# A change to a kernel

A Trainium2 kernel in raw Bass. Each change is traced through the code before it is run; then its result is given, and at the end why.

## The inputs

From the reference program:

~~~python
kernel_name = 'mk_prb_d2_jaxref_r4_43e25d'
~~~

The reference program's inputs, by name, type and shape:

~~~text
L0_attn_x: float32 [2, 2048, 256]
L0_attn_norm1_w: float32 [256]
L0_attn_W_in: float32 [256, 1064]
L0_attn_conv_w: float32 [544, 3]
L0_attn_conv_b: float32 [544]
L0_attn_dt_bias: float32 [8]
L0_attn_A_log: float32 [8]
L0_attn_D: float32 [8]
L0_attn_norm_gate_w: float32 [512]
L0_attn_W_out: float32 [512, 256]
L0_attn_norm2_w: float32 [256]
L0_attn_mlp_w1: float32 [256, 1024]
L0_attn_mlp_b1: float32 [1024]
L0_attn_mlp_w2: float32 [1024, 256]
L0_attn_mlp_b2: float32 [256]
L0_ffn_Wq: float32 [256, 256]
L0_ffn_routers: float32 [255, 256]
L0_ffn_leaf_keys: float32 [256, 256]
L0_ffn_leaf_values: float32 [256, 256]
L0_ffn_Wout_w: float32 [256, 256]
L0_ffn_Wout_b: float32 [256]
L1_attn_in_proj_w: float32 [1156, 256]
L1_attn_conv_w: float32 [640, 1, 4]
L1_attn_conv_b: float32 [640]
L1_attn_dt_bias: float32 [4]
L1_attn_A_log: float32 [4]
L1_attn_D_param: float32 [4]
L1_attn_norm_w: float32 [512]
L1_attn_out_proj_w: float32 [256, 512]
L1_ffn_Wr: float32 [256, 8]
L1_ffn_W1: float32 [8, 256, 1024]
L1_ffn_b1: float32 [8, 1024]
L1_ffn_W2: float32 [8, 1024, 256]
L1_ffn_b2: float32 [8, 256]
~~~

## The kernel

This version passes the check below. Parts that the changes do not touch are left out, as marked.

~~~python
import concourse.bass as bass
from concourse import mybir
from contextlib import ExitStack
P = 128
D = 256
KD = D // P
DI = 512
T = 512
CH = 4
NB, SEQ = 2, 2048
NT = NB * SEQ
STEPS = NT // T
# ... lines 13 to 17 left out
LEAVES = 256
# ... lines 19 to 34 left out
    def __init__(self, sem, per, base=0):
        self.sem, self.per, self.base = sem, per, base
    def wait_ge(self, eng, step, n):
        value = step * self.per + n
        if isinstance(value, int) and value <= 0:
            return
        eng.wait_ge(self.sem, value + self.base if self.base else value)
def counted(signal, per):
    return Signal(signal.sem, per, signal.base + STEPS * signal.per)
class Chain:
    def __init__(self, sem, per, base=0):
# ... lines 46 to 83 left out
def program(nc, d, out):
    ctx = ExitStack()
    with ctx:
# ... lines 87 to 90 left out
        def sig(name, per=1):
            return Signal(sem(name), per)
# ... lines 93 to 97 left out
        flags = sb("flags", [P, STEPS + 1])
# ... lines 99 to 114 left out
        EW = sb("EW", [P, 2, 2 * KD * HID])
        w1 = EW[:, 0, 0:KD * HID].rearrange("p (k n) -> p k n", k=KD)
        w2 = EW[:, 0, KD * HID:].rearrange("p (k n) -> p k n", k=HB)
        wg = EW[:, 1, 0:KD * LEAVES].rearrange("p (k n) -> p k n", k=KD)
        wv = EW[:, 1, 512:1024].rearrange("p (k n) -> p k n", k=KD)
# ... lines 120 to 125 left out
        b2 = sb("b2", [P, 2, D])
# ... lines 127 to 139 left out
        xin = sb("xin", [P, CH, D])
        xp = sb("xp", [P, CH, D])
# ... lines 142 to 144 left out
        hT = sb("hT", [P, KD, T])
        xbuf = sb("xbuf", [P, 5, T + 4])
        u = sb("u", [P, 5, T])
        th = sb("th", [P, 2, T])
        Ct = sb("Ct", [64, T])
# ... lines 150 to 171 left out
        tg = sb("tg", [P, CH, LEAVES])
        lp = sb("lp", [P, 2, CH, LEAVES // 2])
        leaf = sb("leaf", [P, CH, LEAVES])
        lT = sb("lT", [P, KD, T])
        h2T = sb("h2T", [P, KD, T])
        xb = sb("xb", [P, CH, D])
        tt = sb("tt", [P, 2, T])
        am = sb("am", [P, HB, T])
# ... lines 180 to 185 left out
        nT = sb("nT", [P, KD, T])
# ... lines 187 to 203 left out
        xTh, xTl = (sb(n, [P, KD, T], fp32r) for n in ("xTh", "xTl"))
# ... lines 205 to 229 left out
        amh, aml = (sb(n, [P, 4, T], fp32r) for n in ("amh", "aml"))
        bank = [ctx.enter_context(nc.psum_tensor(f"bank{k}", [P, 512], fp32)) for k in range(8)]
        FRONT, BACK = bank[0:2], bank[2:4]
# ... lines 233 to 237 left out
        xnT_d = nc.dram_tensor("xnT_d", [STEPS, P, KD, T], fp32).ap()
        x1_d = nc.dram_tensor("x1_d", [NT, D], fp32).ap()
        rows_d = nc.dram_tensor("rows_d", [NT, ROW], fp32).ap()
        x_rows = d["L0_attn_x"].rearrange("b t d -> (b t) d")
        out_rows = out.rearrange("b t d -> (b t) d")
        x_loaded = sig("x_loaded", 16)
# ... lines 244 to 247 left out
        prepped = sem("prepped")
        fused_full = sem("fused_full")
        a_exp = sem("a_exp")
        pool_prep = sem("pool_prep")
# ... lines 252 to 260 left out
        for L in LAYERS:
            s, n = Signals(), L.name + "_"
            s.buffers = [(u, Ct, dtv, ex, hT, xin)] + ([] if L.tree else [
                (am[:, 0:5, :], am[0:64, 5, :], dtv1, ex1, h2T, xn)])
            s.at(0)
            s.f_full = [sig(n + f"front_full{k}", (len(L.front) if k < 2 else len(L.head)) // 2)
                        for k in range(2 if L.tree else 4)]
            s.seg_full = sig(n + "seg_full", CH * L.segs)
            s.intra_full = sig(n + "intra_full", CH)
            s.yo_full = sig(n + "yo_full", 2 * CH)
            s.cum_full, s.ex = sig(n + "cum_full"), sig(n + "decay_exps")
            s.g_full, s.gm = sig(n + "g_full", CH), sig(n + "g_masked", CH)
            s.v = sig(n + "dt_read")
            s.t1 = sig(n + "inter_read", CH)
            s.bs = sig(n + "b_rows_ready", CH)
            if L.tree:
                s.hT = sig(n + "hT_ready", 2)
            else:
                s.hT_loaded = [sig(n + f"hT_loaded{q}", 8) for q in range(2)]
                s.x_loaded = [sig(n + f"x_loaded{q}", 8) for q in range(2)]
            s.e_in, s.e_out = sig(n + "dt_exp_in"), sig(n + "dt_exp_out")
            s.a = sig(n + "decay_log_ready")
            s.r = sig(n + "log1p_ratio")
            s.w_end = sig(n + "dt_to_end_ready")
            s.xb = sig(n + "proj_ready", 10)
            s.halo = sig(n + "halo_kept", 5)
            s.u = sig(n + "conv_ready", 5)
            s.th = sig(n + "conv_tanh", 5)
            s.xc = sig(n + "conv_silu", 6)
            s.thz = sig(n + "z_tanh", CH)
            s.zs = sig(n + "z_silu", CH)
            s.R = sig(n + "decay_terms", CH)
            s.E = sig(n + "decays", CH * L.segs)
            s.M = sig(n + "mask_ready", CH * L.segs)
            s.xsb = sig(n + "x_rows_ready", CH)
            s.xdt = sig(n + "x_dt_ready", CH)
            s.xs = sig(n + "x_end_ready", CH)
            s.xd = sig(n + "x_D_ready", CH)
            s.S = sig(n + "state_ready", CH + 1)
            s.y0 = sig(n + "y_sum_ready", CH)
            s.yg = sig(n + "y_gated", CH)
            s.ssq = sig(n + "y_squares", CH)
            s.ry = sig(n + "y_rms", CH)
            s.yT = sig(n + "yT_ready", CH)
            s.x2 = sig(n + "mixed", CH)
            sets.append(s)
        mv_sig = sig("var_ready")
        rs_sig = sig("rstd_ready")
        xn_sig = sig("xn_ready", CH)
        h_sig = sig("h_ready", CH)
        kept_sig = sig("xn3_kept")
        gs_sig = sig("gate_scale_ready", 2)
        tg_sig = sig("gate_tanh", CH)
        leaf_sig = sig("leaves_ready")
        lT_sig = sig("leavesT_ready", 2)
        b_full = [sig(f"back_full{k}", len(LAYERS[0].back) // 2) for k in range(2)]
        sq2 = sig("x2_squares", CH)
        r2_sig = sig("x2_rms", 2)
        h2_sig = sig("h2_ready", CH)
        h2T_sig = sig("h2T_ready", 2)
        xb_sig = sig("residual_ready", CH)
        act2 = sig("up_tanh", 2 * HB)
        am_sig = sig("up_silu", HB)
        x1_sig = sig("x1_ready", CH)
        rt_sig = sig("router_read", 2)
        nve_sig = sig("next_var", CH)
        nrs_sig = sig("next_rstd", CH)
        xo_sig = sig("next_xn", CH)
        nT_sig = sig("next_xnT", 2)
        smx_sig = sig("router_shifted")
        sme_sig = sig("router_exp")
# ... lines 332 to 338 stand in the diff
        cnt_sig = sig("hits_counted", CH)
        ph0 = sem("first_count")
        rt_chain = sem("routing_steps")
        ge_ready, pre_full, idx_full, idx_ready = (sem(n) for n in ("above_ready", "prefix_full", "slots_full", "index_ready"))
        iotas = sem("iotas")
        ol_ready = sig("onehot_ready", TILES)
        ol_used = sig("onehot_used", TILES)
        UNITS = 2 * NE
        PAIRS = HB // 2
        gathered = [sig(f"gathered{q}", 64) for q in range(2)]
        scattered = [sig(f"scattered{q}", 64) for q in range(2)]
        xt_full = sig("tokensT_full", KD)
        xt_high, xt_low = sig("tokensT_high", KD), counted(h2_sig, KD)
        up_full = sig("e_up_full", HB)
        gelu_sig = sig("gelu_ready", HB)
        am_high, am_low = counted(nrs_sig, HB), counted(xo_sig, HB)
        down_full = sig("e_down_full", HB)
        gcol_sig = sig("gates_ready")
        ye_sig = sig("weighted_ready", 4)
        w1_loaded, w2_loaded = sig("w1_loaded", 16), sig("w2_loaded", 16)
        w1_high, w1_low = counted(act2, PAIRS), counted(am_sig, PAIRS)
        w2_high, w2_low = counted(x1_sig, PAIRS), counted(rt_sig, PAIRS)
        eb_loaded = counted(x_loaded, 32)
        bias_steps = counted(nve_sig, 4)
        def apart(eng):
            eng.sem_inc(places, 1)
        def front_use(L, name):
            if name in L.head:
                n = L.head.index(name)
                return 2 + n % 2, n // 2
            n = L.front.index(name)
            return n % 2, n // 2
        def back_use(name):
            n = LAYERS[0].back.index(name)
            return n % 2, n // 2
        def front_wait(eng, L, s, i, name):
            k, m = front_use(L, name)
            s.f_full[k].wait_ge(eng, i, m + 1)
            return bank[k]
        def back_wait(eng, b, name):
            k, m = back_use(name)
            b_full[k].wait_ge(eng, b, m + 1)
            return BACK[k]
        def front_reader(s, name):
            kind, n = name.rstrip("0123"), int(name[-1]) if name[-1].isdigit() else 0
            if kind == "hT":
                return s.hT, n + 1
            return {"dt": (s.v, 1), "gate": (tg_sig, 2 * n + 2),
                    "bc": (s.xb, 2), "x": (s.xb, 2 * (n + 2)), "z": (s.zs, n + 1), "xt": (s.xsb, n + 1),
                    "inter": (s.t1, n + 1), "state": (s.S, n + 2)}[kind]
        def back_reader(name):
            kind, n = name.rstrip("01234567"), int(name[-1])
            return {"h2T": (h2T_sig, n + 1), "lT": (lT_sig, n + 1), "up": (act2, 2 * n + 2),
                    "down": (x1_sig, n + 1), "nT": (nT_sig, n + 1), "rt": (rt_sig, n + 1)}[
                        "h2T" if name.startswith("h2T") else kind]
        def open_front(pe, L, s, i, name):
            uses = L.head if name in L.head else L.front
            n = uses.index(name)
            before, step = (uses[n - 2], i) if n >= 2 else (uses[n - 2], i - 1)
            signal, count = front_reader(s, before)
            signal.wait_ge(pe, step, count)
            return bank[front_use(L, name)[0]]
        def open_back(pe, b, name):
            use = LAYERS[0].back
            n = use.index(name)
            before, step = (use[n - 2], b) if n >= 2 else (use[n - 2], b - 1)
            signal, count = back_reader(before)
            signal.wait_ge(pe, step, count)
            return BACK[n % 2]
        def filled(ins, s, L, name):
            ins.then_inc(s.f_full[front_use(L, name)[0]].sem, 1)
        def back_filled(ins, name):
            ins.then_inc(b_full[back_use(name)[0]].sem, 1)
        def all_steps(eng, step):
            step(0, 0, True)
            step(1, 1, True)
            with eng.Fori(2, STEPS - 3, 2) as i:
                step(i, 0, True)
                step(i + 1, 1, True)
            step(STEPS - 2, 0, True)
            step(STEPS - 1, 1, False)
        block = ctx.enter_context(nc.Block())
        @block.sync
        def _(sp):
            def load(dst, src, s, n=16):
                sp.dma_start(dst, src).then_inc(s, 16)
            def rows(name, n):
# ... lines 426 to 434 stand in the diff
            square_load(wq, "wq", w_loaded)
            square_load(wrT, "routersT", w_loaded)
            square_load(lvT, "leafT", w_loaded)
            square_load(woT, "treeoutT", w_loaded)
            load(n1w[:, :], d["n1w"], w_loaded)
            load(b2[:, 0, :], rows("b2", D), w_loaded)
            load(b2[:, 1, :], rows("treeb", D), w_loaded)
            for L, w, s in zip(LAYERS, W, (w_loaded, w_rest)):
                n = L.name
                square_load(w["dt"][:, :, :], n + "_wdt", s)
                square_load(w["bc"][:, :, :], n + "_wbc", s)
                square_load(w["x"][:, :, :], n + "_wx", s)
                square_load(w["z"][:, :, :], n + "_wz", s)
                load(w["conv"][:, :, :], d[n + "_conv"], s)
                load(w["dtb"][:, :], rows(n + "_dtb", L.heads), s)
                load(w["A"][:, :], rows(n + "_alog", L.heads), s)
                load(w["D"][:, :], rows(n + "_D", L.heads), s)
                square_load(w["out"][:, :, :], n + "_wo", s)
                load(w["gn"][:, :], d[n + "_gn"], s)
                if L.tree:
                    square_load(w1, "w1", w_rest)
                    square_load(w2, "w2", w_rest)
                    load(n2w[:, :], d["n2w"], w_rest)
                    square_load(wr[:, :, :], "wr", w_rest)
                    load(b1[:, :], d["b1"], w_rest)
            def store_back(b):
                xo_sig.wait_ge(sp, b, CH)
                sp.dma_start(rows_d[bass.ts(b, T), 0:D].rearrange("(c p) d -> p c d", p=P),
                             xo[:, :, :]).then_inc(rows_stored.sem, 16)
                sp.dma_start(x1_d[bass.ds(T * b, T), :].rearrange("(c p) d -> p c d", p=P),
                             xb[:, :, :]).then_inc(x1_stored.sem, 16)
                nT_sig.wait_ge(sp, b, 2)
                sp.dma_start(xnT_d[b], nT[:, :, :]).then_inc(nT_stored.sem, 16)
# ... lines 468 to 479 stand in the diff
                sp.wait_ge(s.sem, 16 * STEPS)
            sp.wait_ge(phase, 4)
            sp.drain().then_inc(phase, 1)
            s = sets[1]
            def load_hT(i, q):
                front_wait(sp, LAYERS[1], s, i - 2, "z3")
                sp.dma_start(s.at(q).hT_buf[:, :, :], xnT_d[i]).then_inc(s.hT_loaded[q].sem, 16)
            def store_out(b, c):
                s.x2.wait_ge(sp, b, c + 1)
                sp.dma_start(out_rows[bass.ds(b * T + c * P, P), :], x2[:, c, :]).then_inc(out_stored[c].sem, 16)
            def load_x1(i, q):
                s.x2.wait_ge(sp, i - 1, 0)
                sp.dma_start(s.at(q).x_buf[:, :, :], x1_d[bass.ds(T * i, T), :].rearrange("(c p) d -> p c d", p=P)
                             ).then_inc(s.x_loaded[q].sem, 16)
            def load_w1(e):
                sp.dma_start(ws1, d["e_w1"][e].rearrange("(k p) n -> p k n", p=P)).then_inc(w1_loaded.sem, 16)
            def load_w2(e):
                sp.dma_start(ws2, d["e_w2"][e].rearrange("(k p) n -> p k n", p=P)).then_inc(w2_loaded.sem, 16)
            for q in range(2):
                load_hT(q, q)
                load_x1(q, q)
            load_w1(0)
            load_w2(0)
            def step1(i, q):
                for c in range(CH - 1):
                    store_out(i, c)
                load_hT(i + 2, q)
                store_out(i, CH - 1)
                load_x1(i + 2, q)
            step1(0, 0)
            step1(1, 1)
            with sp.Fori(2, STEPS - 3, 2) as i:
                step1(i, 0)
                step1(i + 1, 1)
            for i in (STEPS - 2, STEPS - 1):
                for c in range(CH):
                    store_out(i, c)
            for c in range(CH):
                out_stored[c].wait_ge(sp, STEPS, 0)
            sp.wait_ge(phase, 9)
            sp.drain().then_inc(phase, 1)
            sp.dma_start(eb1[:, :, :], d["e_b1"].rearrange("e p n -> p e n")).then_inc(eb_loaded.sem, 16)
            sp.dma_start(b2f, d["e_b2"]).then_inc(eb_loaded.sem, 16)
            for e in range(1, NE):
                w1_low.wait_ge(sp, e - 1, PAIRS)
                load_w1(e)
                w2_low.wait_ge(sp, e - 1, PAIRS)
                load_w2(e)
            for q in range(2):
                scattered[q].wait_ge(sp, NE, 0)
        pool0 = Chain(sem("pool_steps"), 23)
        poolb = Chain(sem("pool_back0"), 3)
        pool1 = pool0.after(7)
        poolb1 = poolb.after(1)
        poolh1 = Chain(sem("pool_head1"), 21)
        @block.gpsimd
        def _(pool):
            g = nc.gpsimd
            g.memset(ident[:, :], 0.0).then_inc(consts, 1)
            g.memset(triU[:, :], 1.0).then_inc(consts, 1)
            g.memset(strL[:, :], 1.0).then_inc(consts, 1)
            g.memset(ones[:, :], 1.0).then_inc(consts, 1)
            g.memset(flags[:, :], 1.0).then_inc(consts, 1)
            g.memset(nhalf[:, :], -0.5).then_inc(consts, 1)
            pool.wait_ge(consts, 6)
            g.affine_select(out=ident[:, :], in_=ident[:, :], compare_op=ALU.not_equal, fill=1.0, base=0,
# ... lines 546 to 550 left out
            for q in range(0, STEPS + 1, STEPS // NB):
                g.memset(flags[:, q:q + 1], 0.0).then_inc(consts, 1)
            def rstd(i):
                mv_sig.wait_ge(pool, i, 1)
                h_sig.wait_ge(pool, i, 0)
                g.tensor_tensor(rs[:, :], ve[:, :], nhalf[:, 0:8], ALU.pow).then_inc(rs_sig.sem, 1)
            def softplus(L, s, i, ch):
                n, w = CH * L.heads, W[LAYERS.index(L)]
                t = [dts[:, k, 0:n] for k in range(8)]
                def op(ins):
                    ch.put(ins)
                    ch.see(pool)
                    apart(pool)
                s.r.wait_ge(pool, i, 1)
                op(g.tensor_tensor(t[3], t[2], t[2], ALU.mult))
                op(g.tensor_scalar(t[4], t[3], 1.0 / 17, 1.0 / 15, ALU.mult, ALU.add))
                for k in (13, 11, 9, 7, 5, 3, 1):
                    op(g.tensor_tensor(t[4], t[4], t[3], ALU.mult))
                    op(g.tensor_scalar(t[4], t[4], 1.0 / k, None, ALU.add))
                op(g.tensor_tensor(t[5], t[4], t[2], ALU.mult))
                op(g.tensor_scalar(t[6], t[0], 0.0, 0.5, ALU.max, ALU.mult))
                op(g.tensor_tensor(t[5], t[5], t[6], ALU.add))
                s.seg_full.wait_ge(pool, i + 1 - L.lag, 0)
                s.xdt.wait_ge(pool, i + 1 - L.lag, 0)
                apart(pool)
                op(g.tensor_scalar(s.dtv_buf[:, 0, 0:n], t[5], 2.0, None, ALU.mult))
                op(g.tensor_tensor(t[7].rearrange("p (c h) -> p c h", c=CH),
                                   s.dtv_buf[:, 0, 0:n].rearrange("p (c h) -> p c h", c=CH),
                                   w["A"][:, :].unsqueeze(1).to_broadcast([P, CH, L.heads]), ALU.mult))
                g.tensor_scalar(s.dtv_buf[:, 1, 0:n], t[7], LIM, None, ALU.max).then_inc(s.a.sem, 1)
            def terms(L, s, i, c, ch):
                s.a.wait_ge(pool, i, 1)
                s.seg_full.wait_ge(pool, i, c * L.segs)
                nh = L.heads
                v = R[:, 0:nh * P].rearrange("p (h t) -> p h t", h=nh)
                a = s.dtv_buf[:, 1, c * nh:(c + 1) * nh].unsqueeze(2).to_broadcast([P, nh, P])
                g.tensor_tensor(v, triU[:, :].unsqueeze(1).to_broadcast([P, nh, P]), a,
                                ALU.mult).then_inc(s.R.sem, 1)
            def xrows(L, s, i, c):
                nh, hp, q = L.heads, L.hp, c % 2
                s.xsb.wait_ge(pool, i, c + 1)
                s.w_end.wait_ge(pool, i, 1)
                if c >= 2:
                    front_wait(pool, L, s, i, f"state{c-2}")
                else:
                    front_wait(pool, L, s, i - 1, f"state{c+2}")
                x3 = Xsb[:, q, :].rearrange("p (h e) -> p h e", h=nh)
                g.tensor_tensor(Xs[:, q, :].rearrange("p (h e) -> p h e", h=nh), x3,
                                s.dtv_buf[:, 2, c * nh:(c + 1) * nh].unsqueeze(2).to_broadcast([P, nh, hp]),
                                ALU.mult).then_inc(s.xs.sem, 1)
                g.tensor_tensor(XD[:, q, :].rearrange("p (h e) -> p h e", h=nh), x3,
                                W[LAYERS.index(L)]["D"][:, :].unsqueeze(2).to_broadcast([P, nh, hp]),
                                ALU.mult).then_inc(s.xd.sem, 1)
            def gated(L, s, i, c, ch):
                q = c % 2
                s.y0.wait_ge(pool, i, c + 1)
                s.xd.wait_ge(pool, i, c + 1)
                ch.put(g.tensor_tensor(yb[:, q, :], yb[:, q, :], XD[:, q, :], ALU.add))
                ch.see(pool)
                s.zs.wait_ge(pool, i, c + 1)
                g.tensor_tensor(yb[:, q, :], yb[:, q, :], zs[:, q, :], ALU.mult).then_inc(s.yg.sem, 1)
            def y_rms(L, s, i, c, ch):
                s.ssq.wait_ge(pool, i, c + 1)
                s.x2.wait_ge(pool, i, c - 3)
                apart(pool)
                ch.put(g.tensor_scalar(ry[:, c:c + 1], ssq[:, c:c + 1], 1.0 / DI, 1e-5, ALU.mult, ALU.add))
                ch.see(pool)
                g.tensor_tensor(ry[:, c:c + 1], ry[:, c:c + 1], nhalf[:, 0:1], ALU.pow).then_inc(s.ry.sem, 1)
            def back_sum(b):
# ... lines 620 to 625 stand in the diff
                sq2.wait_ge(pool, b, last)
                h2_sig.wait_ge(pool, b, 0)
                part = slice(CH + first, CH + last)
                apart(pool)
                ch.put(g.tensor_scalar(ry[:, part], ssq[:, part], 1.0 / D, 1e-6, ALU.mult, ALU.add))
                ch.see(pool)
                g.tensor_tensor(ry[:, part], ry[:, part], nhalf[:, 0:last - first], ALU.pow).then_inc(r2_sig.sem, 1)
            def tree(i, ch):
                tg_sig.wait_ge(pool, i, CH)
                apart(pool)
                ch.put(g.tensor_scalar(tg[:, :, :], tg[:, :, :], 0.5, 0.5, ALU.mult, ALU.add))
                ch.see(pool)
                n = 1
                src = None
                while n < LEAVES:
                    last = 2 * n == LEAVES
                    dst = (leaf[:, :, :] if last else lp[:, (n.bit_length()) % 2, :, 0:2 * n]
                           ).rearrange("p c (n two) -> p c n two", two=2)
                    gn = tg[:, :, n - 1:2 * n - 1]
                    if last:
                        back_wait(pool, i - 1, "lT1")
                    if n == 1:
                        apart(pool)
                        ch.put(g.tensor_copy(dst[:, :, :, 1], gn))
                        ch.put(g.tensor_scalar(dst[:, :, :, 0], gn, -1.0, 1.0, ALU.mult, ALU.add))
                    else:
                        ch.put(g.tensor_tensor(dst[:, :, :, 1], src, gn, ALU.mult))
                        ch.see(pool)
                        left = g.tensor_tensor(dst[:, :, :, 0], src, dst[:, :, :, 1], ALU.subtract)
                        if last:
                            left.then_inc(leaf_sig.sem, 1)
                        else:
                            ch.put(left)
                    ch.see(pool)
                    if not last:
                        src = lp[:, (n.bit_length()) % 2, :, 0:2 * n]
                    n *= 2
            def next_rstd(b, c):
                nve_sig.wait_ge(pool, b, c + 1)
                xo_sig.wait_ge(pool, b, c - 3)
                g.tensor_tensor(nrs[:, c:c + 1], nve[:, c:c + 1], nhalf[:, 0:1], ALU.pow).then_inc(nrs_sig.sem, 1)
            def step0(f, b, n):
                L, s = LAYERS[0], sets[0]
                if b is not None:
                    poolb.begin(b)
                    y_rms(L, s, b, 3, poolb)
                    back_rms(b, 0, CH - 1, poolb)
                if f is not None:
                    terms(L, s, f, 0, pool0)
                if b is not None:
                    back_rms(b, CH - 1, CH, poolb)
                    h2_sig.wait_ge(pool, b, CH)
                    if f is not None:
                        s.xc.wait_ge(pool, f, 6)
                    back_sum(b)
                if f is not None:
                    pool0.begin(f)
                    xn_sig.wait_ge(pool, f, CH)
# ... lines 684 to 693 stand in the diff
                    for c in range(CH):
                        if c + 2 < CH:
                            terms(L, s, f, c + 2, pool0)
                        gated(L, s, f, c, pool0)
                        if c:
                            y_rms(L, s, f, c - 1, pool0)
                        if c + 2 < CH:
                            xrows(L, s, f, c + 2)
                        if n is not None and c == 2:
                            rstd(n)
                    tree(f, pool0)
                    pool0.end()
                if b is not None:
                    for c in range(CH):
                        next_rstd(b, c)
                    poolb.end()
# ... lines 710 to 716 stand in the diff
                step0(i, i - 1, i + 1)
            step0(STEPS - 1, STEPS - 2, None)
            step0(None, STEPS - 1, None)
            pool.drain().then_inc(phase, 1)
            pool.wait_ge(phase, 5)
            def dt_of(i):
                poolh1.begin(i)
                softplus(L1, s1, i, poolh1)
                poolh1.end()
            def step1(i, q, more):
                pool1.begin(i)
                for c in range(CH):
                    s1.at(q)
                    if c + 1 < CH:
                        xrows(L1, s1, i, c + 1)
                    gated(L1, s1, i, c, pool1)
                    if c:
                        y_rms(L1, s1, i, c - 1, pool1)
                    elif not (isinstance(i, int) and i == 0):
                        poolb1.begin(i - 1)
                        y_rms(L1, s1, i - 1, CH - 1, poolb1)
                        poolb1.end()
                    if c + 2 < CH:
                        terms(L1, s1, i, c + 2, pool1)
                    if more:
                        s1.at(1 - q)
                        if c == 1:
                            dt_of(i + 1)
                        elif c == 2:
                            terms(L1, s1, i + 1, 0, pool1)
                        elif c == 3:
                            xrows(L1, s1, i + 1, 0)
                            terms(L1, s1, i + 1, 1, pool1)
                pool1.end()
            L1, s1 = LAYERS[1], sets[1].at(0)
            dt_of(0)
            terms(L1, s1, 0, 0, pool1)
            xrows(L1, s1, 0, 0)
            terms(L1, s1, 0, 1, pool1)
            all_steps(pool, step1)
            poolb1.begin(STEPS - 1)
            y_rms(L1, s1, STEPS - 1, CH - 1, poolb1)
            poolb1.end()
            pool.drain().then_inc(phase, 1)
            pool.wait_ge(phase, 10)
            g.iota(iotaf[:, :], pattern=[[1, P]], base=0, channel_multiplier=0,
                   allow_small_or_imprecise_dtypes=True).then_inc(iotas, 1)
            g.iota(pidx[:, :], pattern=[[1, 1]], base=0, channel_multiplier=1,
                   allow_small_or_imprecise_dtypes=True).then_inc(iotas, 1)
            g.iota(tidx[:, :, :], pattern=[[0, NE], [1, TILES]], base=0, channel_multiplier=0,
                   allow_small_or_imprecise_dtypes=True).then_inc(iotas, 1)
            g.memset(reset[:, :, :, :], 1.0).then_inc(iotas, 1)
            pool.wait_ge(iotas, 4)
            g.memset(reset[:, :, :, 0:1], 0.0).then_inc(iotas, 1)
            bias_steps.wait_ge(pool, 0, 1)
            g.tensor_tensor(b2sel[:, :, :], ident[0:64, 0:NE].unsqueeze(2).to_broadcast([64, NE, P]),
                            ident[0:64, 32:32 + NE].unsqueeze(2).to_broadcast([64, NE, P]),
                            ALU.add).then_inc(bias_steps.sem, 1)
            def gather(u):
                q = u % 2
                xt_full.wait_ge(pool, u - 2, KD)
                gcol_sig.wait_ge(pool, u - 2, 1)
                for c in range(4):
                    g.indirect_dma_start(out=xg[:, q, c, :], out_offset=None, in_=rows_d,
                                         in_offset=bass.IndirectOffsetOnAxis(
                                             ap=IDX[:, 4 * u + c:4 * u + c + 1], axis=0)
                                         ).then_inc(gathered[q].sem, 16)
            def scatter(u):
# ... lines 785 to 787 left out
                for c in range(4):
                    ye_sig.wait_ge(pool, u, c + 1)
                    g.indirect_dma_start(out=out_rows, out_offset=bass.IndirectOffsetOnAxis(
# ... lines 791 to 804 left out
        def _(act):
# ... lines 806 to 812 left out
            def raw(L, s, i, j):
# ... lines 814 to 822 left out
                a.activation(xbuf[:, blk, L.halo:L.halo + T], p[:, :], ACT.Copy).then_inc(s.xb.sem, 1)
# ... lines 824 to 837 left out
            def head(L, s, i, between=()):
# ... lines 839 to 845 left out
                for j in range(5):
# ... lines 847 to 849 left out
                    if j == 2:
                        leaf_sig.wait_ge(act, i, 0)
                        gs_sig.wait_ge(act, i, 2)
                        for k in range(2):
                            p = front_wait(act, L, s, i, f"gate{k}")
                            for c in range(2 * k, 2 * k + 2):
                                a.activation(tg[:, c, :], p[:, (c % 2) * LEAVES:(c % 2 + 1) * LEAVES], ACT.Tanh,
# ... lines 857 to 957 left out
            with act.Fori(2, STEPS - 1) as i:
                step0(i, i - 1, i + 1)
            step0(STEPS - 1, STEPS - 2, None)
            step0(None, STEPS - 1, None)
# ... lines 962 to 1000 left out
            square(L1, s1, STEPS - 1, CH - 1)
            transposed(L1, s1, STEPS - 1, CH - 1)
# ... lines 1003 to 1013 left out
            def high_w2(e, m):
                w2_loaded.wait_ge(act, e, 16)
                down_full.wait_ge(act, 2 * e - 1, 2 * m + 2)
                sl = slice(2 * m, 2 * (m + 1))
                a.activation(w2h[:, sl, :], ws2[:, sl, :], ACT.Copy).then_inc(w2_high.sem, 1)
            def high_tokens(u):
                up_full.wait_ge(act, u - 1, HB)
                for k in range(KD):
                    xt_full.wait_ge(act, u, k + 1)
                    a.activation(xTh[:, k, :], bank[k][:, :], ACT.Copy).then_inc(xt_high.sem, 1)
            def hidden(u, j):
                up_full.wait_ge(act, u, j + 1)
                am_low.wait_ge(act, u, j - 1)
                a.activation(am2[:, j % 2, :], bank[j % 2][:, :], ACT.Gelu,
                             bias=eb1[:, u // 2, j:j + 1]).then_inc(gelu_sig.sem, 1)
                gelu_sig.wait_ge(act, u, j + 1)
                n = HB * u + j - 3
                down_full.wait_ge(act, n // HB, n % HB)
                a.activation(amh[:, j % 4, :], am2[:, j % 2, :], ACT.Copy).then_inc(am_high.sem, 1)
            for m in range(PAIRS):
                high_w1(0, m)
            for m in range(PAIRS):
                high_w2(0, m)
            high_tokens(0)
            for u in range(UNITS):
                e, q = divmod(u, 2)
                for j in range(HB):
                    hidden(u, j)
                    if q and e + 1 < NE:
                        if j % 2:
                            high_w1(e + 1, j // 2)
                        elif j >= 4:
                            high_w2(e + 1, (j - 4) // 2)
                    elif u and not q and j < 2:
                        high_w2(e, 2 + j)
                if u + 1 < UNITS:
                    high_tokens(u + 1)
        dve0 = Chain(sem("dve_front0"), DF0)
        dven = Chain(sem("dve_norm"), DN)
        dveb = Chain(sem("dve_back0"), DB0)
        dve1 = dve0.after(DF1)
        dveh1 = dveb.after(DH1)
        @block.vector
        def _(dve):
            v = nc.vector
            count = 0
            def scale(out_, factor, second=None):
                nonlocal count
                v.tensor_scalar(out_, out_, factor, second, ALU.mult,
                                ALU.mult if second is not None else ALU.bypass).then_inc(prepped, 1)
                count += 1
            def mixer_weights(L, w):
                scale(w["conv"][:, :, :], 0.5)
                for k in range(CH):
                    scale(w["out"][:, k, :], w["gn"][:, k:k + 1])
                scale(w["A"][:, :], -1.0)
            v.memset(S[:, :], 0.0).then_inc(prepped, 1)
            v.memset(Ct[:, :], 0.0).then_inc(prepped, 1)
            v.memset(xbuf[:, :, 0:4], 0.0).then_inc(prepped, 1)
            v.memset(Bs[:, :, :], 0.0).then_inc(prepped, 1)
            count += 4
            dve.wait_ge(w_loaded, 16 * W_FIRST)
            for k in range(KD):
                scale(W[0]["z"][:, k, :], n1w[:, k:k + 1], 0.5)
                for n in ("x", "bc", "dt"):
                    scale(W[0][n][:, k, :], n1w[:, k:k + 1])
# ... lines 1080 to 1088 stand in the diff
            dve.wait_ge(consts, 9 + NB + 1)
            def rest_of_weights():
                dve.wait_ge(w_rest, 16 * W_REST)
                for k in range(KD):
                    scale(w1[:, k, :], n2w[:, k:k + 1], 0.5)
                    scale(W[1]["z"][:, k, :], 0.5)
                scale(b1[:, :], 0.5)
                dve.wait_ge(a_exp, 2)
                mixer_weights(LAYERS[1], W[1])
                assert count == PREPPED, count
            def norm(i):
                dven.begin(i)
                x_loaded.wait_ge(dve, i, 16)
                for c in range(CH):
                    dven.put(v.bn_stats(st6[:, c, :], xin[:, c, :]))
                dven.see(dve)
                rs_sig.wait_ge(dve, i, 0)
                apart(dve)
                for c in range(CH):
                    dven.put(v.bn_aggr(mv[:, c, :], st6[:, c, :]))
                dven.see(dve)
                dven.put(v.tensor_scalar(ve[:, 0:CH], mv[:, :, 1], 1e-5, None, ALU.add))
                v.tensor_scalar(ve[:, CH:], mv[:, :, 1], 1.0 + 1e-6, 1e-11, ALU.mult,
                                ALU.add).then_inc(mv_sig.sem, 1)
                dven.end()
            def dt_raw(L, s, i):
                n, nh = CH * L.heads, L.heads
                s.a.wait_ge(dve, i, 0)
                p = front_wait(dve, L, s, i, "dt")
                v.tensor_tensor(dts[:, 0, 0:n].rearrange("p (c h) -> p c h", c=CH),
                                p[:, 0:n].rearrange("p (c h) -> p c h", c=CH),
                                W[LAYERS.index(L)]["dtb"][:, :].unsqueeze(1).to_broadcast([P, CH, nh]),
                                ALU.add).then_inc(s.v.sem, 1)
                s.v.wait_ge(dve, i, 1)
                v.scalar_tensor_tensor(out=dts[:, 1, 0:n], in0=dts[:, 0, 0:n], scalar=-1.0,
                                       in1=dts[:, 0, 0:n], op0=ALU.mult,
                                       op1=ALU.min).then_inc(s.e_in.sem, 1)
            def conv(L, s, i, j, ch):
                blk = (j - 1) % 5
                w = W[LAYERS.index(L)]["conv"]
                s.xb.wait_ge(dve, i, 2 * (j + 1))
                for k in range(L.taps - 1):
                    if k:
                        ch.see(dve)
                    ins = v.scalar_tensor_tensor(out=s.u_buf[:, blk, :], in0=xbuf[:, blk, k:k + T],
                                                 scalar=w[:, blk, k:k + 1], in1=s.u_buf[:, blk, :], op0=ALU.mult,
                                                 op1=ALU.add)
                    if k < L.taps - 2:
                        ch.put(ins)
                    else:
                        ins.then_inc(s.u.sem, 1)
            def keep_halo(L, s, i, j):
                blk = (j - 1) % 5
                s.u.wait_ge(dve, i, j + 1)
                v.tensor_scalar(xbuf[:, blk, 0:L.halo], xbuf[:, blk, T:T + L.halo],
                                flags[:, bass.ds(i + 1, 1)], None, ALU.mult).then_inc(s.halo.sem, 1)
            def silu(L, s, i, j, ch):
                blk = (j - 1) % 5
                s.th.wait_ge(dve, i, j + 1)
                if j == 0:
                    n, cp = L.state, L.cpart
                    v.scalar_tensor_tensor(out=s.Ct_buf[0:n, :], in0=th[cp:cp + n, 0, :], scalar=1.0,
                                           in1=s.u_buf[cp:cp + n, 4, :], op0=ALU.add,
                                           op1=ALU.mult).then_inc(s.xc.sem, 1)
                    v.scalar_tensor_tensor(out=s.u_buf[0:n, 4, :], in0=th[0:n, 0, :], scalar=1.0,
                                           in1=s.u_buf[0:n, 4, :], op0=ALU.add, op1=ALU.mult).then_inc(s.xc.sem, 1)
# ... lines 1155 to 1188 left out
            def start(L, s, i):
# ... lines 1190 to 1195 left out
                v.tensor_scalar(S[:, :], S[:, :], flags[0:64, bass.ds(i, 1)], None,
                                ALU.mult).then_inc(s.S.sem, 1)
            def layer_norm(L, s, i):
# ... lines 1199 to 1205 left out
                for c in range(CH):
# ... lines 1207 to 1209 left out
                    v.tensor_scalar(xn[:, c, :], xin[:, c, :], mv[:, c, 0:1], rs[:, c:c + 1],
                                    ALU.subtract, ALU.mult).then_inc(xn_sig.sem, 1)
                front_wait(dve, L, s, i - 1, "hT1")
                for c in range(CH):
                    v.tensor_scalar(h[:, c, :], xin[:, c, :], mv[:, c, 0:1],
# ... lines 1215 to 1281 left out
            def mixed0(s, i, c):
                s.yo_full.wait_ge(dve, i, 2 * c + 2)
                s.ry.wait_ge(dve, i, c + 1)
                if c == 0:
                    xb_sig.wait_ge(dve, i - 1, CH)
# ... lines 1287 to 1290 left out
            def step0(n, f, b):
# ... lines 1292 to 1338 left out
                if b is not None:
                    xb_sig.wait_ge(dve, b, CH)
# ... lines 1341 to 1374 left out
                    v.tensor_tensor(SC[:, bass.ts(b, CH), :], sx[:, 1, :, :],
# ... lines 1376 to 1383 left out
            with dve.Fori(2, STEPS - 1) as i:
                step0(i + 1, i, i - 1)
            step0(None, STEPS - 1, STEPS - 2)
            step0(None, None, STEPS - 1)
            dve.drain().then_inc(phase, 1)
            dve.wait_ge(phase, 5)
            v.memset(S[:, :], 0.0).then_inc(prepped, 1)
            v.memset(xbuf[:, :, 0:4], 0.0).then_inc(prepped, 1)
            dve.wait_ge(prepped, PREPPED + 2)
            v.memset(thr[:, :], 0).then_inc(prepped, 1)
            v.memset(bit[:, :], 1 << 30).then_inc(prepped, 1)
            v.memset(cand[:, :], 1 << 30).then_inc(prepped, 1)
            dve.wait_ge(prepped, PREPPED + 5)
# ... lines 1397 to 1417 left out
            def mixed1(s, i, c):
# ... lines 1419 to 1421 left out
                s.x_loaded[s.q].wait_ge(dve, i, 16 - 8 * s.q)
# ... lines 1423 to 1472 left out
            mixed1(s1, STEPS - 1, CH - 1)
# ... lines 1474 to 1520 left out
            def onehots(e):
                for k in range(TILES):
                    ol_used.wait_ge(dve, e, k - 3)
                    v.tensor_scalar(OL[:, k % 4, :], iotab[:, :],
                                    lof[:, :, :].rearrange("p e t -> p (e t)")[:, bass.ds(e * TILES + k, 1)],
# ... lines 1526 to 1591 left out
        def _(pe):
# ... lines 1593 to 1596 left out
            for k in range(KD):
                sl = slice(k * P, (k + 1) * P)
                for j in range(KD):
                    mm(BACK[k][:, 0:LEAVES], wq[:, j, sl], wrT[:, j, :], j == 0, j == KD - 1)
                for j in range(KD):
                    last = mm(BACK[k][:, LEAVES:2 * LEAVES], lvT[:, j, sl], woT[:, j, :], j == 0, j == KD - 1)
            last.then_inc(fused_full, 1)
            pe.wait_ge(consts, 9 + NB + 1)
            pe.wait_ge(prepped, PREPPED_FIRST)
# ... lines 1606 to 1640 left out
            def head(L, s, i, between=()):
# ... lines 1642 to 1650 left out
                for g in range(2):
                    p = open_front(pe, L, s, i, f"gate{g}")
                    for c in range(2):
                        for k in range(KD):
                            last = mm(p[:, c * LEAVES:(c + 1) * LEAVES], s.hT_buf[:, k, cols(2 * g + c)],
# ... lines 1656 to 1730 left out
            def down(b, c, first, last):
                p = open_back(pe, b, f"down{c}") if first == 0 else BACK[back_use(f"down{c}")[0]]
                parts = [(lT, wv, k) for k in range(KD)] + [(am, w2, k) for k in range(HB)]
# ... lines 1734 to 1800 left out
            pe.wait_ge(prepped, PREPPED)
            step0(1, 0, 2)
            with pe.Fori(2, STEPS - 1) as i:
                step0(i, i - 1, i + 1)
            step0(STEPS - 1, STEPS - 2, None)
            step0(None, STEPS - 1, None)
# ... lines 1807 to 1842 left out
            y_turned(L1, s1, STEPS - 1, CH - 1)
            project(L1, s1, STEPS - 1, CH - 1)
# ... lines 1845 to 1851 left out
            def slots(e):
                for k in range(TILES):
                    ol_ready.wait_ge(pe, e, k + 1)
                    mm(bank[2][:, bass.ds(16 * e, 16)], OL[:, k % 4, :],
                       OHR[:, bass.ds(e * TILES + k, 1), :].rearrange("p a n -> p (a n)"), k == 0,
# ... lines 1857 to 1911 left out
def kernel(**inputs):
# ... lines 1913 to 1922 left out
    def columns(a):
        return np.ascontiguousarray(a.reshape(-1, P).T)
    h = {"L0_attn_x": arr("L0_attn_x")}
    win = {"m0": arr("L0_attn_W_in"), "m1": arr("L1_attn_in_proj_w").T}
    cw = {"m0": arr("L0_attn_conv_w"), "m1": arr("L1_attn_conv_w")[:, 0, :]}
    cb = {"m0": arr("L0_attn_conv_b"), "m1": arr("L1_attn_conv_b")}
    for L, pre in zip(LAYERS, ("L0_attn_", "L1_attn_")):
# ... lines 1930 to 1934 left out
        h[n + "_wbc"] = spread(w[:, at:at + 2 * s].T, place, P).T
# ... lines 1936 to 1942 left out
    h["m0_wo"], h["m1_wo"] = arr("L0_attn_W_out"), arr("L1_attn_out_proj_w").T
# ... lines 1944 to 1946 left out
    h["routersT"] = spread(arr("L0_ffn_routers"), [(0, 0, LEAVES - 1)], LEAVES).T
    h["leafT"] = arr("L0_ffn_leaf_values").T
    h["treeoutT"] = arr("L0_ffn_Wout_w").T
    h["w1"], h["w2"] = arr("L0_attn_mlp_w1"), arr("L0_attn_mlp_w2")
    h["b1"], h["b2"], h["treeb"] = columns(arr("L0_attn_mlp_b1")), arr("L0_attn_mlp_b2"), arr("L0_ffn_Wout_b")
# ... lines 1952 to 1965 left out
~~~

## The check

Each version is built for the chip and then run in the instruction-level simulator with its race detector on. The run must end, and the outputs must be finite and agree with the reference within bounds. A version can fail by a data race, a semaphore race, a deadlock, NaN or inf, wrong values, a read of memory that it has not written, or a refusal by the build. The simulator fills memory that was never written with NaN and refuses most reads of bytes that still belong to an earlier tile.

## Change 1, to the kernel above

~~~diff
--- before.py
+++ after.py
@@ -332,7 +332,7 @@
         sc_sig = sig("scores_ready")
         rows_stored = sig("rows_stored", 16)
         x1_stored = sig("x1_stored", 16)
-        xp_sig = sig("x_residual_ready", CH)
+        xp_sig = sig("x_residual_loaded", 16)
         nT_stored = sig("nT_stored", 16)
         sc_stored = sig("scores_stored", 16)
         out_stored = [counted(stored, 16) for stored in (rows_stored, x1_stored, nT_stored, sc_stored)]
@@ -426,9 +426,12 @@
                 return d[name].partition_broadcast(P)
             def load_x(i):
                 h_sig.wait_ge(sp, i, 0)
-                xp_sig.wait_ge(sp, i, 0)
                 sp.dma_start(xin[:, :, :], x_rows[bass.ds(T * i, T), :].rearrange("(c p) d -> p c d", p=P)
                              ).then_inc(x_loaded.sem, 16)
+            def load_residual(i):
+                xb_sig.wait_ge(sp, i, 0)
+                sp.dma_start(xp[:, :, :], x_rows[bass.ds(T * i, T), :].rearrange("(c p) d -> p c d", p=P)
+                             ).then_inc(xp_sig.sem, 16)
             load_x(0)
             def square_load(dst, name, s):
                 load(dst, d[name].rearrange("(k p) n -> p k n", p=P), s)
@@ -468,12 +471,16 @@
                 sc_sig.wait_ge(sp, b, 1)
                 sp.dma_start(rows_d[bass.ts(b, T), D:ROW].rearrange("(c p) d -> p c d", p=P),
                              SC[:, bass.ts(b, CH), :]).then_inc(sc_stored.sem, 16)
+            load_residual(0)
             load_x(1)
             load_x(2)
+            load_residual(1)
             store_back(0)
             with sp.Fori(1, STEPS - 2) as b:
                 load_x(b + 2)
+                load_residual(b + 1)
                 store_back(b)
+            load_residual(STEPS - 1)
             store_back(STEPS - 2)
             store_back(STEPS - 1)
             for s in (rows_stored, nT_stored, sc_stored, x1_stored):
@@ -620,6 +627,7 @@
                 sets[0].x2.wait_ge(pool, b, CH)
                 x1_stored.wait_ge(pool, b, 0)
                 xo_sig.wait_ge(pool, b, 0)
+                xp_sig.wait_ge(pool, b, 16)
                 for c in range(CH):
                     g.tensor_tensor(xb[:, c, :], x2[:, c, :], xp[:, c, :], ALU.add).then_inc(xb_sig.sem, 1)
             def back_rms(b, first, last, ch):
@@ -684,10 +692,6 @@
                     s.x2.wait_ge(pool, f, 0)
                     apart(pool)
                     g.tensor_copy(xr3[:, :], xn[:, CH - 1, :]).then_inc(kept_sig.sem, 1)
-                    x_loaded.wait_ge(pool, f, 16)
-                    xb_sig.wait_ge(pool, f, 0)
-                    for c in range(CH):
-                        g.tensor_tensor(xp[:, c, :], xin[:, c, :], b2[:, 0, :], ALU.add).then_inc(xp_sig.sem, 1)
                     terms(L, s, f, 1, pool0)
                     xrows(L, s, f, 0)
                     xrows(L, s, f, 1)
@@ -710,7 +714,6 @@
             rstd(0)
             pool.wait_ge(w_loaded, 16 * W_FIRST)
             g.tensor_tensor(b2[:, 0, :], b2[:, 0, :], b2[:, 1, :], ALU.add).then_inc(pool_prep, 1)
-            pool.wait_ge(pool_prep, 1)
             step0(0, None, 1)
             step0(1, 0, 2)
             with pool.Fori(2, STEPS - 1) as i:
@@ -1080,9 +1083,10 @@
             dve.wait_ge(a_exp, 1)
             mixer_weights(LAYERS[0], W[0])
             dve.wait_ge(fused_full, 1)
+            dve.wait_ge(pool_prep, 1)
             for k in range(KD):
                 v.tensor_copy(wg[:, k, :], BACK[k][:, 0:LEAVES]).then_inc(prepped, 1)
-                v.tensor_copy(wv[:, k, :], BACK[k][:, LEAVES:2 * LEAVES]).then_inc(prepped, 1)
+                v.tensor_tensor(wv[:, k, :], BACK[k][:, LEAVES:2 * LEAVES], b2[:, 0, :], ALU.add).then_inc(prepped, 1)
                 count += 2
             assert count == PREPPED_FIRST, count
             dve.wait_ge(prepped, PREPPED_FIRST)
~~~

### Trace

1. Hunks in order.
 - `xp_sig` becomes `sig("x_residual_loaded", 16)`, a DMA semaphore that rises 16 per step.
 - `load_x` loses `xp_sig.wait_ge(sp, i, 0)`. The new `load_residual(i)` DMAs x rows into `xp` after `xb_sig.wait_ge(sp, i, 0)`.
 - The sync queue gains `load_residual` calls for steps 0 to STEPS-1.
 - `back_sum` gains `xp_sig.wait_ge(pool, b, 16)`.
 - Pool `step0` loses the four adds `xp = xin + b2`, with the waits `x_loaded` (f, 16) and `xb_sig` (f, 0).
 - Pool loses `pool.wait_ge(pool_prep, 1)` after the `b2` add.
 - Vector gains `dve.wait_ge(pool_prep, 1)`, and `wv` becomes PSUM plus `b2[:, 0, :]`.

2. Does the arithmetic survive? The tree starts with `gn` and `1 - gn`, and each later level writes `src*gn` and `src - src*gn`, so the 256 leaves of a token sum to 1. `down` multiplies `lT` by `wv` over KD=2 blocks, so a bias added to every leaf row comes out exactly once. Each `wv[:, k, :]` is [128, 256] and `b2[:, 0, :]` is [128, 256], the same bias row on each partition. Up to fp32 rounding the value is unchanged.

3. Is the new operand legal? The add has one input from PSUM (`BACK[k]`) and one from SBUF, on VectorE. The Trainium skill allows a VectorE instruction at most one PSUM tensor input, and that is kept. All starts are at partition 0. The output is fp32 in SBUF.

4. Residual loads, counts. With STEPS=8, `load_residual(0)` waits for value 0 and returns at once. `load_residual(1)` waits for `xb_sig` ≥ 4, which is all of `back_sum(0)`, the reader of `xp`. In the loop, b=1..5 issues residuals 2..6, residual 6 waiting for 24. After the loop residual 7 waits for 28. `back_sum(b)` waits for 16b+16, so 16 for b=0 and 128 for b=7. Only one such DMA is in flight at a time, because residual i+1 waits for sums that themselves waited for residual i. Partial counts therefore cannot mix.

5. Could the sync queue block itself? Before `store_back(0)` it waits for `load_x(2)` (`h_sig` ≥ 8) and then `load_residual(1)` (`xb_sig` ≥ 4). `back_sum(0)` needs `x2` of step 0, `xp_sig` 16, and zero counts of `x1_stored` and `xo_sig`. It does not need `store_back(0)`. At b=3, residual 4 needs `back_sum(3)`, which needs `x1_stored` 48, that is stores 0..2, all issued earlier on the queue. Nothing in this order closes a cycle.

6. Reuse of `xin`. The removed pool adds were a reader of `xin`, so `load_x` no longer needs their wait. The printed remaining readers are `norm` and `layer_norm` on the vector queue. The h loop reads `xin` last; its increment line is left out, but `h_sig` has CH per step and `load_x` waits for 4i. The removed `x_loaded` wait guarded only the removed adds, and so did the removed `xb_sig` wait, now carried by `load_residual`.

7. Who orders `b2` between pool and vector? The pool add is `g.tensor_tensor(b2[:, 0, :], ...).then_inc(pool_prep, 1)` and the vector waits for `pool_prep` ≥ 1. The data order is right. The question is whether that increment can come before the vector continues.

8. Pool order at that place is `rstd(0)`, then `pool.wait_ge(w_loaded, 16 * W_FIRST)`, then the `b2` add. `rstd(0)` begins with `mv_sig.wait_ge(pool, 0, 1)`, whose value is 0*1+1 = 1. A wait of 1 is not skipped, since only values ≤ 0 return. The pool therefore cannot reach the `b2` add until `mv_sig` is at least 1.

9. Who raises `mv_sig`? The printed increment is in the vector's `norm(i)`: `v.tensor_scalar(ve[:, CH:], ...).then_inc(mv_sig.sem, 1)`. No printed `counted` reuse has `mv_sig` as its base. Could `norm(0)` be called before the new wait? The vector program is printed whole from `def _(dve)` through `def norm`: memsets, `w_loaded`, scales, `a_exp`, `mixer_weights`, `fused_full`, the new `pool_prep` wait, the `wv` writes, the `prepped` and `consts` waits, then `def rest_of_weights` and `def norm`. `norm` is a local function defined after these lines, so any call emits instructions after the wait.

10. Could another increment of `pool_prep` release it? The remaining early pool lines left out are 546 to 550. The `consts` total of 9+NB+1 = 12 is six memsets, three flag memsets (q=0,4,8) and three more increments, which fit the selects there. The old `pool.wait_ge(pool_prep, 1)` right after the add was meant to cover that add, so the add is the first increment. The printed code has no other.

11. First trip by hand. Vector: the weights load, `fused_full` reaches 1, then it waits at `pool_prep` = 0. Pool: constants and flags finish, then it waits at `mv_sig` = 0. Vector needs the pool's `b2` add, which follows the pool's wait. Pool needs the vector's `norm(0)`, which follows the vector's wait. Before the change the vector did not wait for `pool_prep`, so `norm(0)` ran and freed the pool. The tensor engine also stays at `pe.wait_ge(prepped, PREPPED_FIRST)`, since the `wv` writes never run.

12. Weighing. The residual DMA, the `xin` reuse and the bias fold hold up on the printed lines. The cycle between `rstd(0)` on pool and `dve.wait_ge(pool_prep, 1)` on vector lies in the prologue and depends on no timing, so it should be met first on every schedule. The forecast is a deadlock before the first step runs.

Verdict before the run: it deadlocks (chance of passing: 3 in 100).

### Result

The version deadlocked.

~~~text
DeadlockException: Deadlock detected!
simulate(): machine quiescent with 24 timeline(s) still parked — deadlock:
  core 0 I-2777: parked on SemWait { wait: SyncWait { sync_type: semaphore, id: 111, ant_name: Some("m0_front_full0"), wait_mode: sem_ge_imm, wait_value: Some(1), wait_reg: None }, receive_overhead_ns: 8 }
  core 0 I-428: parked on SemWait { wait: SyncWait { sync_type: semaphore, id: 194, ant_name: Some("var_ready"), wait_mode: sem_ge_imm, wait_value: Some(1), wait_reg: None }, receive_overhead_ns: 35 }
[cut]
~~~

## Trying a fix

Steps 8 to 11 found this fault: the message's I-428, parked on `var_ready` for 1, fits pool's `rstd(0)`; the list is cut. A repair must raise `pool_prep` before pool waits on vector, so the `b2` add goes ahead of `rstd(0)`.

~~~diff
--- before.py
+++ after.py
@@ -712,7 +712,7 @@
                         next_rstd(b, c)
                     poolb.end()
-            rstd(0)
             pool.wait_ge(w_loaded, 16 * W_FIRST)
             g.tensor_tensor(b2[:, 0, :], b2[:, 0, :], b2[:, 1, :], ALU.add).then_inc(pool_prep, 1)
+            rstd(0)
             step0(0, None, 1)
             step0(1, 0, 2)
~~~

The `b2` add now waits only for `w_loaded`, whose DMAs follow `load_x(0)` on the sync queue with no blocking wait. `pool_prep` then reaches 1, vector writes `wv` and reaches `norm(0)`, and `rstd(0)` is released. No count changes. The remaining risk is a fault the deadlock hid: a left-out reader of `xin`, `xp` or `b2`, or rounding that moves a routing choice. The printed waits make that the lesser chance. Chance of passing: 86 in 100.

The patched version passed the check.

The run confirms that the new order breaks the cycle and that the rest of the change passes with it; the patched version was not run on a chip. The patch cures the fault. It adds no new dependence for `rstd(0)`: vector reaches `norm` only behind its own waits on `w_loaded` and `pool_prep`, so `rstd(0)` already depended on those loads and on the `b2` add. The call of `norm(0)` is left out, but the run could end only because `mv_sig` reached 1. The word "must" in the try is too strong: issuing `norm(0)` on vector ahead of its `pool_prep` wait would also break the cycle, though that was not run.

## Why change 1 failed

The rule comes from the code: each stream passes its waits in its own order, so an increment behind a wait that is never met never comes. Before the change `rstd(0)` also came first, but the vector did not wait for `pool_prep`, so `norm(0)` could run. A chip would hang too: the Trainium skill's page on debugging hangs names unsatisfiable semaphore waits as a usual cause. That was not run.

The trace in hindsight. The forecast was right. Steps 8, 9 and 11 decided it, and they hold: the pool's wait value of 1, `norm` defined only after the new vector wait, and the two waits facing each other.

Recounted: 12 `consts` increments, residual waits of 4, 24 and 28, and `xp_sig` reaching 128 all hold.

Step 10 assigns three increments to left-out lines 546 to 550, and step 6 rests partly on the left-out increment line of the h loop. The patched version settles, for this check, the doubts on the bias fold, the PSUM operand, the residual loads and `xin` reuse taken together, since the repair changes only the place of `rstd(0)`.

To carry over. When a change makes one engine wait for a semaphore from another engine, list every wait ahead of that increment in the other stream, and check that none needs, directly or through a third engine, something the first engine issues only after its new wait.
